# A change to a kernel

A Trainium2 kernel in Tile. Each change is traced through the code before it is run; then its result is given, and at the end why.

## The inputs

The reference program's inputs, by name, type and shape:

~~~text
L0_attn_inputs: float32 [4, 2048, 256]
L0_attn_rotation_params: float32 [16, 16]
L0_attn_entangle_params: float32 [16, 16]
L0_ffn_W_r: float32 [256, 256]
L0_ffn_W_k: float32 [256, 256]
L0_ffn_W_v: float32 [256, 256]
L0_ffn_mu_r: float32 [256]
L0_ffn_mu_k: float32 [256]
L1_attn_wq: float32 [256, 256]
L1_attn_wk: float32 [256, 256]
L1_attn_wv: float32 [256, 256]
L1_attn_w1: float32 [1024, 256]
L1_attn_b1: float32 [1024]
L1_attn_w2: float32 [256, 1024]
L1_attn_b2: float32 [256]
L1_attn_g1: float32 [256]
L1_attn_be1: float32 [256]
L1_attn_g2: float32 [256]
L1_attn_be2: float32 [256]
L1_ffn_w_gate: int32 [768, 256]
L1_ffn_w_up: int32 [768, 256]
L1_ffn_w_down: int32 [256, 768]
~~~

## The kernel

This version passes the check below.

~~~python
from contextlib import ExitStack
import numpy as np
import concourse.bass as bass
import concourse.tile as tile
from concourse import mybir
from concourse._compat import with_exitstack
from concourse.masks import make_identity
FP = mybir.dt.float32
FR = mybir.dt.float32r
I32 = mybir.dt.int32
AF = mybir.ActivationFunctionType
ALU = mybir.AluOpType
AX = mybir.AxisListType
PSUM = bass.MemoryType.PSUM
P = 128
C = 256
CC = C // P
EPS_LN = 1e-5
EPS_ATTN = 1e-6
DEQUANT = float(np.float32(1.0 / 127.0))
HD = 16
GH = 4
HROWS = 64
VW = HD + 1
IB = 512
LEAD = 20
VLAG = 2
class InOrder:
    def __init__(self, tc, engine):
        self._tc, self._engine = tc, engine
    def __getattr__(self, name):
        method = getattr(self._engine, name)
        return lambda *args, **kw: self._tc.keep_in_program_order(method(*args, **kw))
@with_exitstack
def sandwich_kernel(ctx: ExitStack, tc: tile.TileContext, a: dict, out: bass.AP):
    nc = tc.nc
    B, T, _ = a["x"].shape
    NIT = T // P
    NBLK = T // IB
    NTILE = B * NIT
    NG = C // (HD * GH)
    FF = a["w1T"].shape[1]
    HID = a["wgT"].shape[1]
    NF = FF // P
    NHID = HID // P
    const = ctx.enter_context(tc.tile_pool(name="const", bufs=1))
    dram = ctx.enter_context(tc.tile_pool(name="dram", bufs=1, space=bass.MemoryType.DRAM))
    x_rows = a["x"].rearrange("b (t p) c -> p (b t) c", p=P)
    out_rows = out.rearrange("b (t p) c -> p (b t) c", p=P)
    mids = [
        [dram.tile([P, 4, C], FP, tag=f"mid{b}_{k}", name=f"mid{b}_{k}") for k in range(NBLK)]
        for b in range(B)
    ]
    ident = const.tile([P, P], FP, tag="ident", name="ident")
    make_identity(nc, ident)
    neghalf = const.tile([P, NIT], FP, tag="neghalf", name="neghalf")
    nc.gpsimd.memset(neghalf, -0.5)
    qk_scale = const.tile([P, NG], FP, tag="qk_scale", name="qk_scale")
    for i, src in enumerate((a["rot"], a["ent"])):
        nc.scalar.dma_start(
            out=qk_scale[64 * i : 64 * i + 64, :],
            in_=src.rearrange("(n h) d -> (h d) n", h=GH),
        )
    nc.vector.tensor_scalar(
        qk_scale[:64, :], qk_scale[:64, :], 1.0 / float(np.sqrt(HD)), None, ALU.mult
    )
    def vec(name, n):
        t = const.tile([P, n], FP, tag=name, name=name)
        nc.scalar.dma_start(out=t, in_=a[name].rearrange("(c p) -> p c", p=P))
        return t
    mu_r, mu_k = vec("mu_r", CC), vec("mu_k", CC)
    g1, be1, g2, be2 = (vec(n, CC) for n in ("g1", "be1", "g2", "be2"))
    b1 = vec("b1", NF)
    b2 = const.tile([P, C], FP, tag="b2", name="b2")
    nc.scalar.dma_start(out=b2, in_=a["b2"].partition_broadcast(P))
    om_r = const.tile([P, CC], FP, tag="om_r", name="om_r")
    om_k = const.tile([P, CC], FP, tag="om_k", name="om_k")
    for om, mu in ((om_r, mu_r), (om_k, mu_k)):
        nc.vector.tensor_scalar(om, mu, -1.0, 1.0, ALU.mult, ALU.add)
    def weight(pool, name, rows, cols):
        t = pool.tile([P, rows // P, cols], FP, tag=name, name=name)
        nc.scalar.dma_start(out=t, in_=a[name].rearrange("(c p) d -> p c d", p=P))
        return t
    WrT, WkT, WvT, wqT = (weight(const, n, C, C) for n in ("WrT", "WkT", "WvT", "wqT"))
    wkv = const.tile([P, CC, 2 * C], FP, tag="wkv", name="wkv")
    for i, n in enumerate(("wkT", "wvT")):
        nc.scalar.dma_start(
            out=wkv[:, :, i * C : (i + 1) * C], in_=a[n].rearrange("(c p) d -> p c d", p=P)
        )
    w1T = weight(const, "w1T", C, FF)
    w2T = weight(const, "w2T", FF, C)
    def ln_stats(pool, srcs, tag, dve=nc.vector):
        n = len(srcs)
        st = pool.tile([P, n, 6], FP, tag=f"{tag}_st", name=f"{tag}_st")
        mv = pool.tile([P, n, 2], FP, tag=f"{tag}_mv", name=f"{tag}_mv")
        ve = pool.tile([P, n], FP, tag=f"{tag}_ve", name=f"{tag}_ve")
        rs = pool.tile([P, n], FP, tag=f"{tag}_rs", name=f"{tag}_rs")
        for i, s in enumerate(srcs):
            dve.bn_stats(st[:, i, :], s)
            dve.bn_aggr(mv[:, i, :], st[:, i, :])
        dve.tensor_scalar(ve, mv[:, :, 1], EPS_LN, None, ALU.add)
        nc.gpsimd.tensor_tensor(rs, ve, neghalf[:, :n], ALU.pow)
        return mv, rs
    def ln_apply(dst, src, mv, rs, i, dve=nc.vector):
        dve.tensor_scalar(
            dst, src, mv[:, i, 0:1], rs[:, i : i + 1], ALU.subtract, ALU.mult
        )
    with ExitStack() as s:
        att = s.enter_context(tc.tile_pool(name="att", bufs=1))
        att2 = s.enter_context(tc.tile_pool(name="att2", bufs=2))
        ppool = s.enter_context(tc.tile_pool(name="probs", bufs=3))
        ps_1 = s.enter_context(tc.tile_pool(name="ps_1", bufs=3, space=PSUM))
        ps_2 = s.enter_context(tc.tile_pool(name="ps_2", bufs=2, space=PSUM))
        ps_a = s.enter_context(tc.tile_pool(name="ps_a", bufs=1, space=PSUM))
        pe, act, dve = (InOrder(tc, e) for e in (nc.tensor, nc.scalar, nc.vector))
        NGB = B * NG
        STEPS = NIT * NBLK
        xs, xps, qs, ks, xms, picks = {}, [], [], [], [], []
        for r in range(2):
            xp = att.tile([P, NIT, GH * VW + 32 - VW], FP, tag=f"xp{r}", name=f"xp{r}")
            nc.gpsimd.memset(xp, 1.0)
            xps.append(xp)
            qs.append([att.tile([P, T], FR, tag=f"q{r}{p}", name=f"q{r}{p}") for p in range(2)])
            ks.append([att.tile([P, T], FR, tag=f"k{r}{p}", name=f"k{r}{p}") for p in range(2)])
            xm = att.tile([P, 4, P], FR, tag=f"xm{r}", name=f"xm{r}")
            nc.gpsimd.memset(xm.bitcast(FP), 0.0)
            xms.append(xm)
        for p in range(2):
            pick = att.tile([P, P], FR, tag=f"pick{p}", name=f"pick{p}")
            nc.gpsimd.memset(pick.bitcast(FP), 0.0)
            for i in range(2):
                r0 = 64 * i + 32 * p
                nc.gpsimd.memset(pick.bitcast(FP)[r0 : r0 + 2, :], 1.0)
            picks.append(pick)
        stats, maxima, mrows, outs, accs, probs, scores = {}, {}, {}, {}, {}, {}, {}
        def heads(n):
            return xps[n % 2][:, :, : GH * VW].rearrange("p t (h d) -> p t h d", d=VW)
        def load(b):
            xs[b] = att2.tile([P, NIT, C], FP, tag="x", name="x")
            for k in range(NBLK):
                nc.sync.dma_start(
                    out=xs[b][:, 4 * k : 4 * k + 4, :],
                    in_=x_rows[:, b * NIT + 4 * k : b * NIT + 4 * k + 4, :],
                )
        def prep_stats(b, it):
            if it == 0:
                stats[b] = [
                    att2.tile([P, NIT] + more, FP, tag=f"lnx_{t}", name=f"lnx_{t}")
                    for t, more in (("nm", []), ("rs", []), ("mv", [2]), ("st", [6]))
                ]
            nm, rs, mv, st = stats[b]
            dve.bn_stats(st[:, it, :], xs[b][:, it, :])
            dve.bn_aggr(mv[:, it, :], st[:, it, :])
            if it % 4 == 3:
                t = slice(it - 3, it + 1)
                dve.tensor_scalar(nm[:, t], mv[:, t, 0], -1.0, None, ALU.mult)
                nc.gpsimd.tensor_scalar(rs[:, t], mv[:, t, 1], EPS_LN, None, ALU.add)
                nc.gpsimd.tensor_tensor(rs[:, t], rs[:, t], neghalf[:, :4], ALU.pow)
        def prep_x(n, blk):
            b, g = divmod(n, NG)
            nm, rs = stats[b][:2]
            for i in range(4 * blk, 4 * blk + 4):
                nc.gpsimd.tensor_scalar(
                    heads(n)[:, i, :, :HD],
                    xs[b][:, i, g * GH * HD : (g + 1) * GH * HD].rearrange(
                        "p (h d) -> p h d", d=HD
                    ),
                    nm[:, i : i + 1],
                    rs[:, i : i + 1],
                    ALU.add,
                    ALU.mult,
                )
        def prep_xd(n, blk):
            b, g = divmod(n, NG)
            nm, rs = stats[b][:2]
            xd = att.tile([P, 4, 2, GH * HD], FP, tag="xd", name="xd")
            for i in range(4):
                it = 4 * blk + i
                xh = xs[b][:, it, g * GH * HD : (g + 1) * GH * HD]
                nc.gpsimd.tensor_scalar(
                    xd[:, i],
                    xh.unsqueeze(1).broadcast_to([P, 2, GH * HD]),
                    nm[:, it : it + 1],
                    rs[:, it : it + 1],
                    ALU.add,
                    ALU.mult,
                )
            return xd
        def split(n, blk, tick):
            pending[tick] = n, blk, prep_xd(n, blk)
        def prep_qk(n, blk, xd, t):
            for i in range(4):
                pe.transpose(t[:, i, :], xd[:, i].rearrange("p a c -> p (a c)"), ident)
            return lambda: parts_qk(n, blk, t)
        def parts_qk(n, blk, t):
            t = t.rearrange("p i c -> p (i c)")
            scale = qk_scale[:, n % NG : n % NG + 1]
            hi = att2.tile([P, IB], FR, tag="hi", name="hi")
            lo = att2.tile([P, IB], FR, tag="lo", name="lo")
            xe = att.tile([P, IB], FP, tag="xe", name="xe")
            act.activation(hi, t, AF.Copy, scale=scale)
            act.activation(xe, t, AF.Copy, scale=scale)
            nc.gpsimd.tensor_tensor(lo, xe, hi.bitcast(FP), ALU.subtract)
            cols = slice(blk * IB, (blk + 1) * IB)
            for p in range(2):
                for r in range(4):
                    for dst, part, c0 in (
                        (qs[n % 2][p], (hi, lo, hi, lo)[r], 32 * p),
                        (ks[n % 2][p], (hi, hi, lo, lo)[r], 64 + 32 * p),
                    ):
                        nc.sync.dma_start(
                            out=dst.bitcast(FP)[r::4, cols], in_=part.bitcast(FP)[c0 : c0 + 32, :]
                        )
        def product(out, lhs, l0, rhs, r0, half, last):
            rows = slice(HROWS * half, HROWS * (half + 1))
            pe.matmul(
                out, lhsT=lhs[rows, l0 : l0 + P], rhs=rhs[rows, r0 : r0 + IB], start=True, stop=last
            )
        def pass1(st, h):
            n, i = divmod(st, STEPS)
            it, jq = divmod(i, NBLK)
            blk = it // 4
            if it % 4 == 0 and (n, blk) not in maxima:
                maxima[n, blk] = att2.tile([P, 4, GH, NBLK], FP, tag="mx", name="mx")
            t = ps_1.tile([P, IB], FP, tag="s", name="s")
            pair, half = divmod(h, 2)
            product(t, qs[n % 2][pair], it * P, ks[n % 2][pair], jq * IB, half, True)
            dve.tensor_reduce(maxima[n, blk][:, it % 4, h, jq : jq + 1], t, AX.X, ALU.max)
        def pass2(st, h, part):
            n, i = divmod(st, STEPS)
            iq, jt = divmod(i, NIT)
            pair, half = divmod(h, 2)
            if part == 0:
                if half == 0:
                    scores[pair] = ps_2.tile([P, 2, IB], FP, tag="w", name="w")
                product(
                    scores[pair][:, half, :],
                    ks[n % 2][pair],
                    jt * P,
                    qs[n % 2][pair],
                    iq * IB,
                    half,
                    False,
                )
                return
            rows = slice(HROWS * half, HROWS * (half + 1))
            pe.matmul(
                scores[pair][:, half, :],
                lhsT=picks[pair][rows, :],
                rhs=mrows[n, iq][rows, :],
                start=False,
                stop=True,
            )
            if half == 1:
                p = ppool.tile([P, 2, IB], FP, tag=f"p{pair}", name=f"p{pair}")
                act.activation(p, scores.pop(pair), AF.Exp)
                probs[st, pair] = p
        def max_parts(n, blk):
            xm = xms[blk % 2]
            nm = att2.tile([P, 4, 2, 2], FP, tag="nm", name="nm")
            dve.tensor_reduce(
                nm.rearrange("p t a s -> p t (a s)"),
                maxima.pop((n, blk)),
                AX.X,
                ALU.max,
                negate=True,
            )
            parts = xm.rearrange("p t (s a k) -> p t a s k", s=2, a=4)[:, :, :2]
            dve.tensor_copy(parts[..., 0], nm)
            dve.tensor_tensor(
                parts[..., 1], nm, parts.bitcast(FP)[..., 0], ALU.subtract
            )
        def max_rows(n, blk, t):
            xm = xms[blk % 2]
            for i in range(4):
                pe.transpose(t[:, i, :], xm.bitcast(FP)[:, i, :], ident)
            m = att2.tile([P, IB], FR, tag="mrow", name="mrow")
            mrows[n, blk] = m
            return lambda: act.copy(m, t.rearrange("p i c -> p (i c)"))
        def values(st):
            n, i = divmod(st, STEPS)
            iq, jt = divmod(i, NIT)
            if jt == 0:
                accs[n, iq] = ps_a.tile([P, IB], FP, tag="acc", name="acc")
            acc = accs[n, iq]
            for h in range(GH):
                pe.matmul(
                    acc[32 * h : 32 * h + 32, :],
                    lhsT=xps[n % 2][:, jt, h * VW : h * VW + 32],
                    rhs=probs[st, h // 2][:, h % 2, :],
                    start=(jt == 0),
                    stop=(jt == NIT - 1),
                )
            for pair in range(2):
                probs.pop((st, pair))
        def evacuate(n, iq):
            o = att2.tile([P, IB], FP, tag="oT", name="oT")
            act.copy(o, accs.pop((n, iq)))
            return o
        def finish(n, iq, o):
            b, g = divmod(n, NG)
            t = ps_1.tile([P, 4, GH, 32], FP, tag="s", name="ot")
            for i in range(4):
                pe.transpose(
                    t[:, i, :, :].rearrange("p h d -> p (h d)"), o[:, i * P : (i + 1) * P], ident
                )
            rec = att2.tile([P, 4, GH], FP, tag="rec", name="rec")
            dve.reciprocal(rec, t[:, :, :, HD])
            if g == 0 and iq == 0:
                outs[b] = att.tile([P, NIT, C], FP, tag="attn", name="attn")
            dst = outs[b][:, 4 * iq : 4 * iq + 4, g * GH * HD : (g + 1) * GH * HD]
            dve.tensor_tensor(
                dst.rearrange("p i (h d) -> p i h d", d=HD),
                t[:, :, :, :HD],
                rec.unsqueeze(3).broadcast_to([P, 4, GH, HD]),
                ALU.mult,
            )
            if g == NG - 1:
                attn = outs[b][:, 4 * iq : 4 * iq + 4, :]
                st, mv, rs = (
                    att2.tile([P, 4] + more, FP, tag=f"lno_{t}", name=f"lno_{t}")
                    for t, more in (("st", [6]), ("mv", [2]), ("rs", []))
                )
                def sums(i):
                    dve.bn_stats(st[:, i, :], attn[:, i, :])
                    dve.bn_aggr(mv[:, i, :], st[:, i, :])
                def end():
                    nc.gpsimd.tensor_scalar(rs, mv[:, :, 1], EPS_LN, None, ALU.add)
                    nc.gpsimd.tensor_tensor(rs, rs, neghalf[:, :4], ALU.pow)
                    for i in range(4):
                        ln_apply(attn[:, i, :], attn[:, i, :], mv, rs, i, nc.gpsimd)
                    xb = xs[b][:, 4 * iq : 4 * iq + 4, :]
                    nc.gpsimd.tensor_tensor(xb, xb, attn, ALU.add)
                    nc.sync.dma_start(out=mids[b][iq], in_=xb)
                for i in range(4):
                    at(now[0] + 1 + i, lambda i=i: sums(i))
                at(now[0] + 4, end)
        later, now, pending, rows, done = {}, [0], {}, [], []
        def at(tick, fn):
            later.setdefault(tick, []).append(fn)
        load(0)
        load(1)
        for blk in range(NBLK):
            for i in range(4):
                prep_stats(0, 4 * blk + i)
            t = ps_2.tile([P, 2, 4, P], FP, tag="w", name="t")
            prep_qk(0, blk, prep_xd(0, blk), t[:, 1])()
        for blk in range(NBLK):
            prep_x(0, blk)
        for n in range(1, NGB):
            t0 = (n - 1) * STEPS + LEAD + VLAG + 4
            if n % NG == 0:
                if n > NG:
                    at(t0 - 3 * STEPS, lambda b=n // NG: load(b))
                for it in range(NIT):
                    at(t0 - 20 + it, lambda b=n // NG, it=it: prep_stats(b, it))
            for blk in range(NBLK):
                t = (n - 1) * STEPS + 25 + 8 * blk
                at(t - 3, lambda n=n, blk=blk, t=t: split(n, blk, t))
                at(t + 1, lambda n=n, blk=blk: prep_x(n, blk))
        order = (
            ((1, 3), (2, 0), (3, 0), (2, 1), (3, 1), (1, 0))
            + ((1, 1), (2, 2), (3, 2), (2, 3), (1, 2), (3, 3))
        )
        for tick in range(NGB * STEPS + LEAD + VLAG):
            now[0] = tick
            st1, st2 = tick, tick - LEAD
            if st2 >= VLAG:
                st = st2 - VLAG
                values(st)
                if st % NIT == NIT - 1:
                    n, iq = st // STEPS, st % STEPS // NIT
                    done.append((n, iq, evacuate(n, iq)))
            for kind, h in order:
                if kind == 1 and st1 < NGB * STEPS:
                    pass1(st1, h)
                if kind > 1 and 0 <= st2 < NGB * STEPS:
                    pass2(st2, h, kind - 2)
            if st1 < NGB * STEPS and st1 % 16 == 15:
                n, blk = st1 // STEPS, st1 % STEPS // 16
                max_parts(n, blk)
                rows.append((n, blk))
            turned = []
            if (tick % 16 == 1 and rows) or tick in pending:
                t = ps_2.tile([P, 2, 4, P], FP, tag="w", name="t")
                if tick % 16 == 1 and rows:
                    turned.append(max_rows(*rows.pop(), t[:, 0]))
                if tick in pending:
                    turned.append(prep_qk(*pending.pop(tick), t[:, 1]))
            if tick % 16 == 1 and done:
                finish(*done.pop())
            for fn in turned:
                fn()
            for fn in later.pop(tick, []):
                fn()
        finish(*done.pop())
        while later:
            now[0] = min(later)
            for fn in later.pop(now[0]):
                fn()
    pe, act, dve = (InOrder(tc, e) for e in (nc.tensor, nc.scalar, nc.vector))
    wpool = ctx.enter_context(tc.tile_pool(name="wpool", bufs=1))
    wq = {
        n: wpool.tile([P, rows // P, cols], FP, tag=n, name=n)
        for n, rows, cols in (("wgT", C, HID), ("wuT", C, HID), ("wdT", HID, C))
    }
    NB = B * NBLK
    LAG_A, LAG_B, LAG_I = 2, 2 + NBLK, 3 + NBLK
    blocks = ctx.enter_context(tc.tile_pool(name="blocks", bufs=LAG_I + 2))
    quer = ctx.enter_context(tc.tile_pool(name="quer", bufs=LAG_B - LAG_A + 1))
    small = ctx.enter_context(tc.tile_pool(name="small", bufs=LAG_B - LAG_A + 2))
    one = ctx.enter_context(tc.tile_pool(name="one", bufs=1))
    two = ctx.enter_context(tc.tile_pool(name="two", bufs=2))
    three = ctx.enter_context(tc.tile_pool(name="three", bufs=3))
    ps_t = ctx.enter_context(tc.tile_pool(name="ps_t", bufs=2, space=PSUM))
    ps_m = ctx.enter_context(tc.tile_pool(name="ps_m", bufs=4, space=PSUM))
    ps_kv = ctx.enter_context(tc.tile_pool(name="ps_kv", bufs=1, space=PSUM))
    def convert(name):
        wi = one.tile(list(wq[name].shape), I32, tag="gT", name="wi")
        nc.sync.dma_start(out=wi, in_=a[name].rearrange("(c p) d -> p c d", p=P))
        dve.tensor_scalar(wq[name], wi, DEQUANT, None, ALU.mult)
    kvms, vs = [], []
    for r in range(2):
        kvm = one.tile([P, CC, P + 4], FP, tag=f"kvm{r}", name=f"kvm{r}")
        nc.gpsimd.memset(kvm, 0.0)
        kvms.append(kvm)
        v = one.tile([P, CC, P + 4], FP, tag=f"v{r}", name=f"v{r}")
        nc.gpsimd.memset(v, 1.0 / T)
        vs.append(v)
    def mm_tile():
        return ps_m.tile([P, IB], FP, tag="m", name="m")
    def linear(dst, lhs, rhs, n):
        for c in range(n):
            pe.matmul(dst, lhsT=lhs(c), rhs=rhs(c), start=(c == 0), stop=(c == n - 1))
    def sums(src, tag, pool=two):
        return ln_stats(pool, [src[:, i, :] for i in range(4)], tag, dve)
    def apply(dst, src, stats):
        for i in range(4):
            ln_apply(dst[:, i, :], src[:, i, :], *stats, i, dve)
    def norm(dst, src, stats):
        mv, rs = stats
        nb = two.tile([P, 4], FP, tag="nb", name="nb")
        nc.gpsimd.tensor_tensor(nb, mv[:, :, 0], rs, ALU.mult)
        nc.gpsimd.tensor_scalar(nb, nb, -1.0, None, ALU.mult)
        for i in range(4):
            act.activation(
                dst[:, i, :],
                src[:, i, :],
                AF.Identity,
                bias=nb[:, i : i + 1],
                scale=rs[:, i : i + 1],
            )
    def to_channels(src, evac):
        for c in range(CC):
            t = ps_t.tile([P, 4, P], FP, tag="t", name="t")
            for i in range(4):
                pe.transpose(t[:, i, :], src[:, i, c * P : (c + 1) * P], ident)
            evac(c, t.rearrange("p i k -> p (i k)"))
    def block_tile(tag):
        return (three if tag == "h" else two).tile([P, 4, C], FP, tag=tag, name=tag)
    def residual(x, o):
        for i in range(4):
            nc.gpsimd.tensor_tensor(x[:, i, :], x[:, i, :], o[:, i, :], ALU.add)
    def elu1(dst, src, n):
        e = three.tile([P, IB], FP, tag="tmp", name="elu")
        dve.tensor_scalar(e[:, :n], src, 0.0, None, ALU.min)
        act.activation(e[:, :n], e[:, :n], AF.Exp)
        dve.scalar_tensor_tensor(dst, src, 0.0, e[:, :n], ALU.max, ALU.add)
    xs, before, queries, kvacc, tails = {}, {}, {}, {}, {}
    def load(j):
        xs[j] = blocks.tile([P, 4, C], FP, tag="x", name="x")
        nc.sync.dma_start(out=xs[j], in_=mids[j // NBLK][j % NBLK])
    def stage_f(j):
        x = xs[j]
        st = sums(x, "lnf")
        yield "sums"
        h = block_tile("h")
        norm(h, x, st)
        yield "norm"
        hT = one.tile([P, CC, IB + 1], FP, tag="hT", name="hT")
        if j % NBLK == 0:
            dve.memset(hT[:, :, 0:1], 0.0)
        else:
            dve.tensor_copy(hT[:, :, 0:1], tails[j - 1])
        to_channels(h, lambda c, t: act.copy(hT[:, c, 1 : IB + 1], t))
        tails[j] = two.tile([P, CC, 1], FP, tag="tail", name="tail")
        dve.tensor_copy(tails[j], hT[:, :, IB : IB + 1])
        yield "turn"
        mixed = []
        for mu, om, nm in ((mu_r, om_r, "xr"), (mu_k, om_k, "xk")):
            m = one.tile([P, CC, IB], FP, tag=nm, name=nm)
            for c in range(CC):
                w = three.tile([P, IB], FP, tag="tmp", name="shift")
                act.activation(w, hT[:, c, 0:IB], AF.Copy, scale=om[:, c : c + 1])
                dve.scalar_tensor_tensor(
                    m[:, c, :], hT[:, c, 1 : IB + 1], mu[:, c : c + 1], w, ALU.mult, ALU.add
                )
            mixed.append(m)
        xr, xk = mixed
        yield "mix"
        ka = one.tile([P, CC, IB], FP, tag="ka", name="ka")
        for d in range(CC):
            kp = mm_tile()
            linear(kp, lambda c: WkT[:, c, d * P : (d + 1) * P], lambda c: xk[:, c, :], CC)
            act.activation(ka[:, d, :], kp, AF.Relu)
            nc.gpsimd.tensor_tensor(ka[:, d, :], ka[:, d, :], ka[:, d, :], ALU.mult)
            yield f"k{d}"
        r = one.tile([P, 4, C], FP, tag="r", name="r")
        for i in range(4):
            rp = mm_tile()
            linear(
                rp[:, :C], lambda c: xr[:, c, i * P : (i + 1) * P], lambda c: WrT[:, c, :], CC
            )
            act.activation(r[:, i, :], rp[:, :C], AF.Sigmoid)
        yield "r"
        o = block_tile("o")
        for i in range(4):
            vp = mm_tile()
            linear(
                vp[:, :C], lambda c: ka[:, c, i * P : (i + 1) * P], lambda c: WvT[:, c, :], CC
            )
            dve.tensor_tensor(o[:, i, :], vp[:, :C], r[:, i, :], ALU.mult)
        yield "v"
        st = sums(o, "lno")
        yield "osums"
        apply(o, o, st)
        residual(x, o)
        yield "x"
    def affine(dst, g, be):
        return lambda c, t: act.activation(
            dst[:, c, :], t, AF.Identity, bias=be[:, c : c + 1], scale=g[:, c : c + 1]
        )
    def stage_a(j):
        x, k = xs[j], j % NBLK
        before[j] = st = sums(x, "lna", small)
        yield "sums"
        h = block_tile("h")
        norm(h, x, st)
        st = sums(h, "lnz")
        yield "norm"
        norm(h, h, st)
        yield "norm2"
        zT = two.tile([P, CC, IB], FP, tag="zT", name="zT")
        to_channels(h, affine(zT, g1, be1))
        yield "turn"
        queries[j] = QT = quer.tile([P, CC, IB], FP, tag="QT", name="QT")
        for d in range(CC):
            qp = mm_tile()
            linear(qp, lambda c: wqT[:, c, d * P : (d + 1) * P], lambda c: zT[:, c, :], CC)
            elu1(QT[:, d, :], qp, IB)
            yield f"q{d}"
        if k == 0:
            kvacc[0] = [ps_kv.tile([P, P + 4], FP, tag=f"kv{c}", name=f"kv{c}") for c in range(CC)]
        kv = kvacc[0]
        def gather(i, K, V):
            for c in range(CC):
                pe.matmul(
                    kv[c],
                    lhsT=K[:, c * P : (c + 1) * P],
                    rhs=V[:, c, :],
                    start=(k == 0 and i == 0),
                    stop=(k == NBLK - 1 and i == 3),
                )
        last = None
        for i in range(4):
            kvp = mm_tile()
            linear(kvp, lambda c: zT[:, c, i * P : (i + 1) * P], lambda c: wkv[:, c, :], CC)
            K = two.tile([P, C], FP, tag="K", name="K")
            elu1(K, kvp[:, :C], C)
            V = vs[i % 2]
            act.activation(
                V[:, :, :P],
                kvp[:, C:].rearrange("p (c d) -> p c d", c=CC),
                AF.Copy,
                scale=1.0 / T,
            )
            if last:
                gather(*last)
            last = i, K, V
            yield f"kv{i}"
        gather(*last)
        if k == NBLK - 1:
            kvm = kvms[j // NBLK % 2]
            for c in range(CC):
                for g in range(4):
                    rows = slice(32 * g, 32 * g + 32)
                    dve.tensor_copy(kvm[rows, c, rows], kv[c][rows, rows])
                    dve.tensor_copy(
                        kvm[rows, c, P + g : P + g + 1], kv[c][rows, P + g : P + g + 1]
                    )
        yield "kv4"
    def stage_b(j):
        x, kvm, QT = xs[j], kvms[j // NBLK % 2], queries.pop(j)
        mv, rs = before.pop(j)
        hb = two.tile([P, 4, C], FP, tag="hb", name="hb")
        for i in range(4):
            ln_apply(hb[:, i, :], x[:, i, :], mv, rs, i, nc.gpsimd)
        yield "pre"
        for i in range(4):
            mp = mm_tile()
            m3 = mp[:, : CC * (P + 4)].rearrange("p (c k) -> p c k", c=CC)
            for c in range(CC):
                pe.matmul(
                    m3[:, c, :],
                    lhsT=QT[:, c, i * P : (i + 1) * P],
                    rhs=kvm[:, c, :],
                    start=True,
                    stop=True,
                )
            zr = two.tile([P, CC, 4], FP, tag="zr", name="zr")
            dve.tensor_scalar(zr, m3[:, :, P : P + 4], EPS_ATTN / T, None, ALU.add)
            dve.reciprocal(zr, zr)
            msg = three.tile([P, C], FP, tag="msg", name="msg")
            dve.tensor_tensor(
                msg.rearrange("p (c h v) -> p c h v", c=CC, h=4),
                m3[:, :, :P].rearrange("p c (h v) -> p c h v", h=4),
                zr.unsqueeze(3).broadcast_to([P, CC, 4, 32]),
                ALU.mult,
            )
            nc.gpsimd.tensor_tensor(hb[:, i, :], hb[:, i, :], msg, ALU.add)
        yield "msg"
        st = sums(hb, "lnb")
        yield "sums"
        z = block_tile("h")
        norm(z, hb, st)
        yield "norm"
        zT = two.tile([P, CC, IB], FP, tag="zT", name="zT")
        to_channels(z, affine(zT, g2, be2))
        yield "turn"
        hf = one.tile([P, NF, IB], FP, tag="hf", name="hf")
        for f in range(NF):
            fp = mm_tile()
            linear(fp, lambda c: w1T[:, c, f * P : (f + 1) * P], lambda c: zT[:, c, :], CC)
            act.activation(hf[:, f, :], fp, AF.Gelu, bias=b1[:, f : f + 1])
            if f % 2:
                yield f"up{f // 2}"
        o = block_tile("o")
        for i in range(4):
            yp = mm_tile()
            linear(yp[:, :C], lambda f: hf[:, f, i * P : (i + 1) * P], lambda f: w2T[:, f, :], NF)
            dve.tensor_tensor(o[:, i, :], yp[:, :C], b2, ALU.add)
            nc.gpsimd.tensor_tensor(o[:, i, :], o[:, i, :], hb[:, i, :], ALU.add)
            yield f"down{i}"
        st = sums(o, "lno")
        yield "osums"
        apply(o, o, st)
        residual(x, o)
        yield "x"
    def stage_i(j):
        x = xs.pop(j)
        st = sums(x, "lni")
        yield "sums"
        h = block_tile("h")
        norm(h, x, st)
        yield "norm"
        hT = two.tile([P, CC, IB], FP, tag="zT", name="hT")
        to_channels(h, lambda c, t: dve.tensor_copy(hT[:, c, :], t))
        yield "turn"
        gT = one.tile([P, NHID, IB], FP, tag="gT", name="gT")
        for f in range(NHID):
            gp, up = mm_tile(), mm_tile()
            for w, dst in ((wq["wgT"], gp), (wq["wuT"], up)):
                linear(dst, lambda c: w[:, c, f * P : (f + 1) * P], lambda c: hT[:, c, :], CC)
            gs = three.tile([P, IB], FP, tag="tmp", name="gs")
            act.activation(gs, gp, AF.Silu)
            dve.tensor_tensor(gT[:, f, :], gs, up, ALU.mult)
            yield f"gate{f}"
        o = block_tile("o")
        for i in range(4):
            yp = mm_tile()
            linear(
                yp[:, :C],
                lambda f: gT[:, f, i * P : (i + 1) * P],
                lambda f: wq["wdT"][:, f, :],
                NHID,
            )
            act.copy(o[:, i, :], yp[:, :C])
            yield f"down{i}"
        st = sums(o, "lno")
        yield "osums"
        apply(o, o, st)
        residual(x, o)
        nc.sync.dma_start(out=out_rows[:, 4 * j : 4 * j + 4, :], in_=x)
        yield "x"
    FULL = (
        "b:msg f:turn i:turn i:gate0 a:turn f:mix i:gate1 b:sums i:gate2 f:k0 b:norm i:gate3 f:k1 "
        "b:turn i:gate4 i:gate5 f:r b:up0 f:v b:up1 f:osums b:up2 f:x b:up3 a:q0 b:down0 a:q1 "
        "next:a.sums b:down1 b:down2 next:a.norm b:down3 a:kv0 next:b.pre i:down0 b:osums a:kv1 "
        "i:down1 b:x a:kv2 next:a.norm2 i:down2 next:i.sums a:kv3 next:f.sums i:down3 a:kv4 "
        "next:i.norm next:f.norm i:osums i:x"
    )
    RAMP = (
        "f:turn f:mix a:turn a:q0 a:q1 f:k0 f:k1 a:kv0 a:kv1 f:r a:kv2 f:v a:kv3 next:f.sums a:kv4 "
        "f:osums next:f.norm f:x next:a.sums next:a.norm next:a.norm2 next:b.pre"
    )
    MAKE = {"f": (stage_f, 0), "a": (stage_a, LAG_A), "b": (stage_b, LAG_B), "i": (stage_i, LAG_I)}
    live = {}
    def step(p, stage, part):
        make, lag = MAKE[stage]
        j = p - lag
        if not 0 <= j < NB:
            return
        if (stage, j) not in live:
            live[stage, j] = make(j)
        name = next(live[stage, j])
        assert name == part, (stage, j, name, part)
    for j in range(2):
        load(j)
    step(0, "f", "sums")
    step(0, "f", "norm")
    for p in range(NB + LAG_I):
        if p < 3:
            convert(("wgT", "wuT", "wdT")[p])
        for item in (RAMP if p < LAG_B else FULL).split():
            stage, part = item.split(":")
            if stage == "next":
                stage, part = part.split(".")
                step(p + 1, stage, part)
            else:
                step(p, stage, part)
        if p + 2 < NB:
            load(p + 2)
_PLAIN = {
    "x": "L0_attn_inputs",
    "rot": "L0_attn_rotation_params",
    "ent": "L0_attn_entangle_params",
    "mu_r": "L0_ffn_mu_r",
    "mu_k": "L0_ffn_mu_k",
    "b1": "L1_attn_b1",
    "b2": "L1_attn_b2",
    "g1": "L1_attn_g1",
    "be1": "L1_attn_be1",
    "g2": "L1_attn_g2",
    "be2": "L1_attn_be2",
}
_TRANSPOSED = {
    "WrT": "L0_ffn_W_r",
    "WkT": "L0_ffn_W_k",
    "WvT": "L0_ffn_W_v",
    "wqT": "L1_attn_wq",
    "wkT": "L1_attn_wk",
    "wvT": "L1_attn_wv",
    "w1T": "L1_attn_w1",
    "w2T": "L1_attn_w2",
    "wgT": "L1_ffn_w_gate",
    "wuT": "L1_ffn_w_up",
    "wdT": "L1_ffn_w_down",
}
def kernel(**inputs):
    import concourse.bacc as bacc
    from concourse.bass_utils import run_bass_kernel_spmd
    nc = bacc.Bacc("TRN2", target_bir_lowering=False, num_devices=1)
    arrays, aps = {}, {}
    def give(name, array):
        array = np.ascontiguousarray(array)
        arrays[f"in_{name}"] = array
        aps[name] = nc.dram_tensor(
            f"in_{name}", array.shape, mybir.dt.from_np(array.dtype), kind="ExternalInput"
        ).ap()
    for name, key in _PLAIN.items():
        give(name, np.asarray(inputs[key]))
    for name, key in _TRANSPOSED.items():
        give(name, np.asarray(inputs[key]).T)
    out = nc.dram_tensor("out", arrays["in_x"].shape, FP, kind="ExternalOutput").ap()
    with tile.TileContext(nc) as tc:
        sandwich_kernel(tc, aps, out)
    r = run_bass_kernel_spmd(nc, [arrays], core_ids=[0])
    return r.results[0]["out"]
~~~

## The check

Each version is built for the chip and then run in the instruction-level simulator with its race detector on. The run must end, and the outputs must be finite and agree with the reference within bounds. A version can fail by a data race, a semaphore race, a deadlock, NaN or inf, wrong values, a read of memory that it has not written, or a refusal by the build. The simulator fills memory that was never written with NaN and refuses most reads of bytes that still belong to an earlier tile. Tile gives a tile its slot at its first write; tiles of one tag take their slots in the order in which the code first writes them, while other ready work may be reordered; a deadlock over slots is found when the kernel is built.

## Change 1, to the kernel above

~~~diff
--- before.py
+++ after.py
@@ -406,7 +406,7 @@
     }
     NB = B * NBLK
     LAG_A, LAG_B, LAG_I = 2, 2 + NBLK, 3 + NBLK
-    blocks = ctx.enter_context(tc.tile_pool(name="blocks", bufs=LAG_I + 2))
+    blocks = ctx.enter_context(tc.tile_pool(name="blocks", bufs=LAG_I + 3))
     quer = ctx.enter_context(tc.tile_pool(name="quer", bufs=LAG_B - LAG_A + 1))
     small = ctx.enter_context(tc.tile_pool(name="small", bufs=LAG_B - LAG_A + 2))
     one = ctx.enter_context(tc.tile_pool(name="one", bufs=1))
@@ -487,7 +487,7 @@
         dve.tensor_copy(tails[j], hT[:, :, IB : IB + 1])
         yield "turn"
         mixed = []
-        for mu, om, nm in ((mu_r, om_r, "xr"), (mu_k, om_k, "xk")):
+        for mu, om, nm in ((mu_k, om_k, "xk"), (mu_r, om_r, "xr")):
             m = one.tile([P, CC, IB], FP, tag=nm, name=nm)
             for c in range(CC):
                 w = three.tile([P, IB], FP, tag="tmp", name="shift")
@@ -496,7 +496,7 @@
                     m[:, c, :], hT[:, c, 1 : IB + 1], mu[:, c : c + 1], w, ALU.mult, ALU.add
                 )
             mixed.append(m)
-        xr, xk = mixed
+        xk, xr = mixed
         yield "mix"
         ka = one.tile([P, CC, IB], FP, tag="ka", name="ka")
         for d in range(CC):
@@ -683,15 +683,15 @@
         nc.sync.dma_start(out=out_rows[:, 4 * j : 4 * j + 4, :], in_=x)
         yield "x"
     FULL = (
-        "b:msg f:turn i:turn i:gate0 a:turn f:mix i:gate1 b:sums i:gate2 f:k0 b:norm i:gate3 f:k1 "
-        "b:turn i:gate4 i:gate5 f:r b:up0 f:v b:up1 f:osums b:up2 f:x b:up3 a:q0 b:down0 a:q1 "
-        "next:a.sums b:down1 b:down2 next:a.norm b:down3 a:kv0 next:b.pre i:down0 b:osums a:kv1 "
-        "i:down1 b:x a:kv2 next:a.norm2 i:down2 next:i.sums a:kv3 next:f.sums i:down3 a:kv4 "
-        "next:i.norm next:f.norm i:osums i:x"
+        "f:turn i:turn b:msg i:gate0 a:turn last:i.osums f:mix i:gate1 b:sums last:i.x i:gate2 f:k0 "
+        "b:norm i:gate3 f:k1 f:r b:turn i:gate4 b:up0 i:gate5 f:v b:up1 f:osums b:up2 f:x b:up3 "
+        "a:q0 next:f.sums b:down0 a:q1 next:a.sums b:down1 next:f.norm b:down2 next:a.norm b:down3 "
+        "a:kv0 next:b.pre i:down0 b:osums a:kv1 i:down1 b:x a:kv2 next:a.norm2 i:down2 next:i.sums "
+        "a:kv3 i:down3 a:kv4 next:i.norm"
     )
     RAMP = (
-        "f:turn f:mix a:turn a:q0 a:q1 f:k0 f:k1 a:kv0 a:kv1 f:r a:kv2 f:v a:kv3 next:f.sums a:kv4 "
-        "f:osums next:f.norm f:x next:a.sums next:a.norm next:a.norm2 next:b.pre"
+        "f:turn a:turn f:mix a:q0 next:a.sums a:q1 f:k0 next:a.norm f:k1 a:kv0 next:f.sums a:kv1 "
+        "next:a.norm2 a:kv2 next:f.norm a:kv3 f:r a:kv4 f:v f:osums f:x next:b.pre"
     )
     MAKE = {"f": (stage_f, 0), "a": (stage_a, LAG_A), "b": (stage_b, LAG_B), "i": (stage_i, LAG_I)}
     live = {}
@@ -708,16 +708,16 @@
         load(j)
     step(0, "f", "sums")
     step(0, "f", "norm")
-    for p in range(NB + LAG_I):
+    for p in range(NB + LAG_I + 1):
         if p < 3:
             convert(("wgT", "wuT", "wdT")[p])
         for item in (RAMP if p < LAG_B else FULL).split():
             stage, part = item.split(":")
-            if stage == "next":
+            at = p
+            if stage in ("next", "last"):
+                at = p + 1 if stage == "next" else p - 1
                 stage, part = part.split(".")
-                step(p + 1, stage, part)
-            else:
-                step(p, stage, part)
+            step(at, stage, part)
         if p + 2 < NB:
             load(p + 2)
 _PLAIN = {
~~~

### Trace

1. Hunks in order.
 - `blocks` goes from `LAG_I + 2` to `LAG_I + 3` buffers of tag `x`, each [128,4,256] fp32.
 - `stage_f` builds `xk` before `xr` (pool `one`; the `tmp` tiles rotate).
 - The unpack `xk, xr = mixed` follows that order.
 - `FULL` and `RAMP` are reordered, with a new `last:` prefix. Tags `zT`, `h`, `o` and the `m` banks are touched by order only.
 - The main loop gains one trip, and `at` becomes p-1, p or p+1.

2. Constants. `st1 % STEPS // 16` must match `it // 4`, and 4*NBLK steps make one block, so NBLK = 4, T = 2048, NIT = 16. The lags are A 2, B 6, I 7. The asserted names `up0`..`up3` require NF = 8 (FF = 1024); `gate0`..`gate5` require NHID = 6 (HID = 768). So `blocks` goes from 9 to 10 slots.

3. Mixed order. The list holds (`xk`, `xr`) and is unpacked as `xk, xr`. `WkT` still consumes `xk` and `WrT` still consumes `xr`. The swap is consistent.

4. Generator names. For f, `next:f.sums`, `next:f.norm`, then `turn mix k0 k1 r v osums x` matches the yields in both lists. For a: `sums norm norm2`, then `turn q0 q1 kv0..kv4`. For b: `pre`, then `msg sums norm turn up0..3 down0..3 osums x`. For i: `sums norm`, `turn gate0..5 down0..3`, then `last:i.osums`, `last:i.x` one trip later. At p = 6, `last:i` gives j = -2 and returns. The final trip p = NB+7 gives `last:i` j = NB-1, so the last output is stored. No assertion trips.

5. Is a block `x` reused too early? The end of trip p loads block p+2. With 10 slots it replaces block p-8, whose last use is `last:i.x` of trip p, with j = p-1-7 = p-8. That release is traced before the load, so the tenth slot covers the deferral.

6. Does 4096 B more per partition fit? The growth is not small against an already full layout, so the second phase is summed with tiles padded to 32 B (the attention pools have closed).
 - `const`: ident 512, neghalf 64, qk_scale 32, seven vectors 224, b2 1024, om 64 = 1920. Weights are 4*2048 + 4096 + 8192 + 8192 = 28672. Together 30592.
 - `wpool`: 3*6144 = 18432.
 - `blocks`: 10*4096 = 40960.
 - `quer`: 5*4096 = 20480.
 - `small`: 6*(96+32+32+32) = 1152.
 - `one`: kvm 2112, v 2112, hT 4128, xr, xk, ka and r 16384, hf 16384, gT 12288 = 53408.
 - `two`: 2*(o 4096 + K 1024 + zT 4096 + hb 4096 + tail, nb, zr 96 + five stat sets 960) = 28736.
 - `three`: 3*(h 4096 + tmp 2048 + msg 1024) = 21504.
 The sum is 215264 B.

7. The limit. The Trainium skill's SBUF page gives 224 KiB active per partition less 16 KiB of descriptor scratch, about 208 KiB or 212992 B. The earlier version sums to 211168 B and fits by 1824 B. The changed one is over by 2272 B. Dropping the 32 B padding recovers only several hundred bytes, so the excess remains. The build has no space for the tenth block.

8. The `o` tag (2 slots): f's `o` ends at `f:x`, before `b:down0`. Then b's and i's overlap, and `last:i.x` comes before the next `f:v`. Never more than two are live. For `h` (3 slots), the f, a and i norms fill three, and `b:norm` follows all three turns. Both tags close.

9. The `zT` tag (2 slots), at p = 7, the first trip with all stages. First writes in order are i's `hT` at `i:turn`, a's `zT` at `a:turn`, b's `zT` at `b:turn`. The first is read through `i:gate5`, the second through `a:kv3`. Can b's third tile get a slot? Its `affine` activation must wait for the matmuls of `i:gate5`. The new order is `b:turn i:gate4 b:up0 i:gate5`. The matmuls of `b:up0` read b's `zT`, and `pe` is an `InOrder` wrapper, so `gate5` cannot pass `up0`. Hence `up0` waits on the affine, the affine on the release by `gate5`, and `gate5` on `up0`: a cycle.

10. Checking that against the old order: `b:turn i:gate4 i:gate5 f:r b:up0` put `gate5` ahead of `up0`. Gates 4 and 5 need four `m` banks, exactly `bufs=4`, while `act` is held at the affine. That ran, and the new interleaving does not. This is a second fault, independent of space.

11. Other moved reads. `next:i.sums` follows `b:x` of the same block. `next:a.sums` reads a block whose `f:x` ended in the previous trip. `kvm` is filled at `a:kv4` one trip before b's first `msg` of that batch. These close by those positions.

12. Weighing. Two build-time faults are present: a layout about 2.2 KiB over the usable partition, and a slot cycle on `zT` at p = 7. Pools must be placed before slots in them can be handed out, so the space refusal is expected to be met first. The printed lines do not show the builder's order of checks, and the "about" in the 208 KiB leaves a chance that the cycle is reported instead. The forecast is a refusal for lack of SBUF, with deadlock the close second.

Verdict before the run: the build refuses it (chance of passing: 4 in 100).

### Result

The version was refused by the build.

~~~text
ValueError: Not enough space for pool "three" with 21 kb per partition, max_allocated=0 in MemoryType.SB. There was 18.625 kb per partition left
  Pool allocated at kernel.py:414
  line 766, in kernel: sandwich_kernel(tc, aps, out)
~~~

## Trying a fix

Steps 6 and 7 found it: pool "three" needs 21 kb, 18.625 kb is left, so 2.375 kb is missing. `msg` can share tag `K`: `b:msg` follows the previous trip's `a:kv4`. Step 9's `zT` cycle is mended too, with `i:gate5` before `b:up0`.

~~~diff
--- before.py
+++ after.py
@@ -611,5 +611,5 @@
             dve.tensor_scalar(zr, m3[:, :, P : P + 4], EPS_ATTN / T, None, ALU.add)
             dve.reciprocal(zr, zr)
-            msg = three.tile([P, C], FP, tag="msg", name="msg")
+            msg = two.tile([P, C], FP, tag="K", name="msg")
             dve.tensor_tensor(
                 msg.rearrange("p (c h v) -> p c h v", c=CC, h=4),
@@ -685,5 +685,5 @@
     FULL = (
         "f:turn i:turn b:msg i:gate0 a:turn last:i.osums f:mix i:gate1 b:sums last:i.x i:gate2 f:k0 "
-        "b:norm i:gate3 f:k1 f:r b:turn i:gate4 b:up0 i:gate5 f:v b:up1 f:osums b:up2 f:x b:up3 "
+        "b:norm i:gate3 f:k1 f:r b:turn i:gate4 i:gate5 b:up0 f:v b:up1 f:osums b:up2 f:x b:up3 "
         "a:q0 next:f.sums b:down0 a:q1 next:a.sums b:down1 next:f.norm b:down2 next:a.norm b:down3 "
         "a:kv0 next:b.pre i:down0 b:osums a:kv1 i:down1 b:x a:kv2 next:a.norm2 i:down2 next:i.sums "
~~~

Pool "three" drops by 3072 B to 18 kb, under the 18.625 kb left; "two" does not grow, and the tenth block stays. Each `msg` is read by the next gpsimd addition, and no `K` is live then, so two slots do. Gates 4 and 5 fill four `m` banks, then release `zT` for the affine before `up0`. The remaining risk is another slot cycle in the reordered lists. Chance of passing: 88 in 100.

The patched version passed the check.

The run confirms that both edits together build and pass the check; it was not run on a chip. Neither hunk was run alone, so the pass does not prove that the `zT` cycle would have stopped the build. The patch cures the space fault and keeps the tenth block. It gives up `msg`'s third buffer and the place of `b:up0` between `i:gate4` and `i:gate5`. No other place needs mending for space.

## Why change 1 failed

Pools open together share one partition: each must fit, with all its tags and buffers, in what the pools placed before it leave. With nine blocks every pool fitted, leaving 1664 B spare. By the code a second rule applies, which no run tested alone: on an in-order engine, no work that a tile's release needs may stand behind work that waits for that tile's slot.

On a chip. The build refuses this version, so no program exists and nothing reaches a chip.

The trace in hindsight. Steps 6 and 7 decided it: the tenth block adds 4096 B, more than was spare.

Step 7 has false margins. "fits by 1824 B" should be 1664, and "over by 2272 B" should be 2432, by the message. Step 12's "about 2.2 KiB" repeats the second slip; the excess is 2.375 KiB. The 212992 B limit is 160 B above what the message leaves under the same sums; the source of those bytes is not printed.

The result settles step 12's doubt: the space refusal came first.

Steps 9 and 10 named a second fault, the `zT` cycle at p = 7. It was not run, but the order `b:turn i:gate4 b:up0 i:gate5` with two slots and the in-order `pe` supports it.

To carry over. When a pool gains a buffer, as here to cover a longer tile life, add up in bytes all the SBUF pools open together against what the partition holds. When a reordering moves the uses of tiles, check each shared tag's slots against the new in-order engine sequence.
